# A change to a kernel

A Trainium2 kernel in raw Bass. Each change is traced through the code before it is run; then its result is given, and at the end why.

## The inputs

The reference program's inputs, by name, type and shape:

~~~text
L0_attn_x: float32 [8, 256, 128]
L0_attn_Wq: float32 [128, 128]
L0_attn_Wk: float32 [128, 128]
L0_attn_Wv: float32 [128, 128]
L0_attn_Wo: float32 [128, 128]
L0_attn_lq1: float32 [8]
L0_attn_lk1: float32 [8]
L0_attn_lq2: float32 [8]
L0_attn_lk2: float32 [8]
L0_ffn_Wr: float32 [128, 8]
L0_ffn_br: float32 [8]
L0_ffn_W1: float32 [8, 128, 512]
L0_ffn_b1: float32 [8, 512]
L0_ffn_g1: float32 [8, 512]
L0_ffn_be1: float32 [8, 512]
L0_ffn_W2: float32 [8, 512, 128]
L0_ffn_b2: float32 [8, 128]
L0_ffn_g2: float32 [8, 128]
L0_ffn_be2: float32 [8, 128]
~~~

## The kernel

This version passes the check below. Parts that the changes do not touch are left out, as marked.

~~~python
from contextlib import ExitStack
import math
import concourse.bass as bass
from concourse import mybir
F32 = mybir.dt.float32
BF16 = mybir.dt.bfloat16
I32 = mybir.dt.int32
U32 = mybir.dt.uint32
ALU = mybir.AluOpType
ACT = mybir.ActivationFunctionType
X = mybir.AxisListType.X
P = 128
BATCH, SEQ, DIM = 8, 256, 128
TOK = BATCH * SEQ
TT = TOK // P
NE, TOPK, FF = 8, 2, 512
FC = FF // P
SLOT_TILES = TOPK * TOK // P + NE - 1
PAIRS = (SLOT_TILES + 1) // 2
EPS = 1e-5
BIG = 3.0e38
HEADS, HD, SUB = 8, 8, 16
# ... lines 23 to 30 left out
ROW = DIM + 1
HALF = TT // 2
NOWHERE = 16384.0
def experts(eng, eid, n, count):
# ... lines 35 to 42 stand in the diff
    def begin(self, ins):
        ins.then_inc(self.sem, 1)
        self.n += 1
    def settle(self):
        self.eng.wait_ge(self.sem, self.n)
class LoopSteps:
    def __init__(self, eng, sem):
        self.eng, self.sem, self.base, self.n = eng, sem, 0, 0
    def start(self, base):
        self.base, self.n = base, 0
    def __call__(self, ins):
        ins.then_inc(self.sem, 1)
        self.n += 1
        self.eng.wait_ge(self.sem, self.base + self.n)
def build(nc, x, Wq, Wk, Wv, Wo, lq1, lk1, lq2, lk2, Wr, br, W1, b1, g1, be1, W2, b2, g2, be2, out, stages=("f1", "at", "f2")):
    with ExitStack() as ctx:
        def sb(name, shape, dt=F32):
            return ctx.enter_context(nc.sbuf_tensor(name, shape, dt))
        def sem(name):
# ... lines 62 to 67 left out
        xr_dram = nc.dram_tensor("xr_scratch", [NE * TOK + (NE - 1) * P, ROW], F32).ap()
        xs = sb("xs", [P, TT, DIM])
        row_buf = [sb(f"row_buf{i}", [P, HALF * TOPK * ROW]) for i in range(2)]
        xn = row_buf[0][:, 0:TT * DIM].rearrange("p (t d) -> p t d", d=DIM)
# ... lines 72 to 76 left out
        rows = early[0:96, 5632:5632 + P]
# ... lines 78 to 92 left out
        brb = sb("brb", [P, NE])
# ... lines 94 to 96 left out
        rows_of = [v[:].rearrange("p (t k w) -> p t k w", k=TOPK, w=ROW) for v in row_buf]
        ident = sb("ident", [P, P])
        ones = sb("ones", [P, P])
        iota_rep = sb("iota_rep", [P, P, 8], BF16)
        tcol16 = sb("tcol16", [P, TOPK * TT], BF16)
        ones16 = sb("ones16", [P, P], BF16)
        before = sb("before", [P, P], BF16)
        eps_c = sb("eps_c", [P, 1])
# ... lines 105 to 111 left out
        mv = sb("mv", [P, TT, 2])
        sdev = sb("sdev", [P, TT])
        rstd = sb("rstd", [P, TT])
        lg = sb("lg", [P, TT, NE])
# ... lines 116 to 120 left out
        picked = sb("picked", [P, TT, NE], BF16)
# ... lines 122 to 152 left out
        slot2 = hi_i
# ... lines 154 to 173 left out
        s_ld_x = sem("s_ld_x")
        s_ld_w = sem("s_ld_w")
        s_ld_w2 = sem("s_ld_w2")
        s_ld_w1 = sem("s_ld_w1")
        s_bc = sem("s_bc")
        s_ld_a = sem("s_ld_a")
        s_lam = sem("s_lam")
        s_const = sem("s_const")
        s_pool = sem("s_pool")
        s_dve = sem("s_dve")
        s_cols = sem("s_cols")
        s_colc = sem("s_colc")
        s_b1d = sem("s_b1d")
        s_w2g = sem("s_w2g")
        s_brb = sem("s_brb")
        s_wmix = sem("s_wmix")
        s_mixed = sem("s_mixed")
        s_w2c = sem("s_w2c")
        s_b2m = sem("s_b2m")
        s_be2x = sem("s_be2x")
        s_mask = sem("s_mask")
        s_out = sem("s_out")
        s_diag = sem("s_diag")
# ... lines 197 to 229 left out
        prob = early[:].rearrange("p (g s e) -> p g s e", g=HEADS, s=2)
# ... lines 231 to 238 left out
        a_names = ("wT wTc lam lame var rs xn xTp xTc proj qkv vc kcopy kTp kTc qTp qTc s smax mparts mTp mTc "
                   "st prob o oTv ot ow msq rms onorm oTp oTc res x2 vaug astep bstep dstep").split()
        A = {n: sem(f"at_{n}") for n in a_names}
        names = {"f1": "xnst oh slotp", "f2": "base pos sc"}
        common = ("mv sd xn xnTp xnTc lgp top gexp picked rankp slot eid "
                  "xg0 xg1 xg2 xg3 xTp xTc h relu bn mv1 sq1 hTp hTc A ya mv2 sq2 yz yf yst0 yst1 "
                  "dest yld0 yld1 pcomb comb lstep gsum gTp gTc be2 be2a")
# ... lines 246 to 252 stand in the diff
            return (b // 2 + b % 2) * ROWS
        def first_row(t, k):
            u = TOPK * t + k
            return sems["f1"][f"xg{u}"], 16 * len(range(u, SLOT_TILES, 4)) + 16
        def loads(b):
            ring = (sems["f2"]["yld0"], sems["f2"]["yld1"], sems["f1"]["dest"], s_ld_w2)
            return ring[b % 4], 16 * (b // 4 + 1) + (16 if b % 4 == 3 else 0)
        def moe_sync(sp, S, first):
            if first:
                sp.wait_ge(S["xn"], TT)
                sp.dma_start(xn_dram.rearrange("(p t) d -> p t d", p=P), xn).then_inc(S["xnst"], 16)
            if first:
                for p in range(PAIRS):
                    k = min(2, SLOT_TILES - 2 * p)
# ... lines 267 to 274 stand in the diff
                p = n // 2
                v = sp.value_load(addr[0:1, n:n + 1], min_val=0, max_val=(NE * TT + NE - 2) * P)
                if p >= 2:
                    sp.wait_ge(S["xTp"], p - 1)
                    sp.wait_ge(S["dest"], p - 1)
                sp.dma_start(xgw[:, n % 4, :], xr_dram[bass.ds(v, P), :]).then_inc(S[f"xg{n % 4}"], 16)
            sp.wait_ge(S["yst0"], 16 * PAIRS)
            sp.wait_ge(S["yst1"], 16 * (SLOT_TILES - PAIRS))
            rows_y = y_dram[YBASE:YBASE + TOPK * TOK, :].rearrange("(p a) d -> p a d", p=P)
            for b in LOAD_ORDER:
                loaded, full = loads(b)
                if b >= 4:
                    sp.wait_ge(loaded, full - 16)
                sp.dma_start(yk_last[:, 2 * b:2 * b + 2].rearrange("p t k d -> p (t k) d"), rows_y[:, 4 * b:4 * b + 4, :]).then_inc(loaded, 16)
# ... lines 289 to 320 stand in the diff
                    for j in tiles[p]:
                        n = 2 * p + j
                        last = pool.tensor_scalar(dest_u[:, n:n + 1], xgw[:, n % 4, DIM:ROW], spare[:, n:n + 1], None, ALU.min)
# ... lines 324 to 326 left out
                for p in range(PAIRS):
                    pool.wait_ge(S["dest"], p + 1)
                    pool.wait_ge(S["yf"], p + 1)
                    for j in tiles[p]:
                        pool.indirect_dma_start(out=y_dram, out_offset=bass.IndirectOffsetOnAxis(ap=dest_u[:, 2 * p + j:2 * p + j + 1], axis=0),
                                                in_=yo[:, p % 2, j, :], in_offset=None).then_inc(S[f"yst{p % 2}"], 16)
# ... lines 333 to 335 left out
            pool.wait_ge(S["xnst"], 16)
            pool.wait_ge(S["slot"], 1)
            def gather(n, u):
                pool.indirect_dma_start(out=xg[:, u, :], out_offset=None, in_=xn_dram,
                                        in_offset=bass.IndirectOffsetOnAxis(ap=slot_u[:, n:n + 1], axis=0)
                                        ).then_inc(S[f"xg{u}"], 16)
            tiles = [range(min(2, SLOT_TILES - 2 * p)) for p in range(PAIRS)]
            for n in range(4):
                gather(n, n)
            for p in range(2, 4):
# ... lines 346 to 355 stand in the diff
            pool.wait_ge(F["base"], 1)
# ... lines 357 to 364 stand in the diff
                act.wait_ge(S["lgp"], 1)
            act.copy(turned_slot(g), turn_bank(g)[:].rearrange("p (a b) -> p a b", a=4)).then_inc(S["xnTc"], 1)
        def routing_banks(d):
            rows_at, small = {BATCH - 2: (3, 4), BATCH - 1: (2, 1)}.get(d, (0, 1))
            small = bank[small]
            return bank[rows_at][:, 0:2 * P], small[:, 0:2 * NE], small[:, 2 * NE:4 * NE]
        def turned_batch(act, S, d):
            act.wait_ge(S["xnTp"], d + 1)
            if d >= 2:
                act.wait_ge(S["lgp"], d - 1)
            act.copy(xnT[:, d % 2, 0:2, :], routing_banks(d)[0].rearrange("p (a b) -> p a b", a=2)).then_inc(S["xnTc"], 1)
        def turn_batch(pe, S, d):
            pe.wait_ge(S["xn"], 2 * d + 2)
            for j in range(2):
                t = 2 * d + j
# ... lines 380 to 388 stand in the diff
        def batch_ranks(pe, S, d):
            pe.wait_ge(S["picked"], d + 1)
            o = routing_banks(d)[2]
            pe.matmul(o.rearrange("p (a e) -> p a e", a=2), ones16[:], picks[:, d, 0, None, :].to_broadcast([P, 2, NE]), start=True, stop=False)
            pe.matmul(o[:, NE:2 * NE], ones16[:], picks[:, d, 1, :], start=False, stop=False)
            pe.matmul(o, before[:], picks[:, d, 1:3, :].rearrange("p s e -> p (s e)"), start=False, stop=True).then_inc(S["rankp"], 1)
        def batch_best(dve, S, step, d):
            dve.wait_ge(S["lgp"], d + 1)
            o = routing_banks(d)[1]
            for j in range(2):
                step.begin(dve.max(best8[:, 2 * d + j, :], o[:, j * NE:(j + 1) * NE]))
        def batch_places(dve, S, step, d):
            o = routing_banks(d)[1]
            step.settle()
            for j in range(2):
                step.begin(dve.max_index(place8[:, 2 * d + j, :], best8[:, 2 * d + j, :], o[:, j * NE:(j + 1) * NE]))
        def batch_marks(dve, S, step, d):
            step.settle()
            if d == 0:
                dve.wait_ge(S["base"], 5)
            t2 = slice(2 * d, 2 * d + 2)
            shape = [P, TOPK, 2, NE]
            step(dve.tensor_tensor(oh[:, :, t2, :], place8[:, t2, 0:TOPK].rearrange("p t k -> p k t")[:, :, :, None].to_broadcast(shape),
                                   lo_iota[:, None, None, 0:NE].to_broadcast(shape), ALU.is_equal))
            dve.tensor_tensor(picks[:, d, 1:3, :], oh[:, 0, t2, :], oh[:, 1, t2, :], ALU.add).then_inc(S["picked"], 1)
            dve.wait_ge(S["picked"], d + 1)
            with nc.allow_low_precision(reason="whole numbers up to 128 are exact in bf16"):
                total = dve.tensor_reduce(picks[:, d + 1, 0, :], picks[:, d].rearrange("p s e -> p e s"), X, ALU.add)
            if d < BATCH - 1:
                step(total)
            else:
                total.then_inc(S["base"], 1)
        def batch_slots(dve, S, d):
            dve.wait_ge(S["rankp"], d + 1)
            t2 = slice(2 * d, 2 * d + 2)
            dve.tensor_tensor(gmix[:, :, t2, :], oh[:, :, t2, :],
                              routing_banks(d)[2].rearrange("p (a e) -> p a e", a=2)[:, None].to_broadcast([P, TOPK, 2, NE]),
                              ALU.mult).then_inc(S["pos"], 1)
            dve.wait_ge(S["pos"], 2 * d + 1)
            with nc.allow_low_precision(reason="one whole number and zeros"):
                dve.tensor_reduce(slot2[:].rearrange("p (k t) -> p k t", k=TOPK)[:, :, t2], gmix[:, :, t2, :], X, ALU.add).then_inc(S["pos"], 1)
# ... lines 430 to 441 left out
            last.then_inc(s_mixed, 1)
        def own_bias(act, a, b):
# ... lines 444 to 459 stand in the diff
                        act.copy(cols[:], bank[6][:, 0:96]).then_inc(s_colc, 1)
                        act.wait_ge(s_cols, 2)
# ... lines 462 to 468 stand in the diff
                act.wait_ge(s_ld_w2, 16)
                w2g = w2c[:].rearrange("p (a d) -> p a d", d=DIM)
# ... lines 471 to 490 left out
            def copy_xT(m, u, k=2):
                act.wait_ge(S["xTp"], m + 1)
                if not (isinstance(m, int) and m < 2):
                    act.wait_ge(S["h"], m - 1)
                act.activation(xT[:, u, 0:k, :], bank[0][:, 0:k * P].rearrange("p (j e) -> p j e", j=k), ACT.Copy, bias=1.0).then_inc(S["xTc"], 1)
# ... lines 496 to 501 left out
            def sqrt1(m, u, k=2):
                act.wait_ge(S["mv1"], m + 1)
                act.activation(sd1[:, u, 0:k], mv1[:, u, 0:k, 1], ACT.Sqrt, bias=eps_c[:]).then_inc(S["sq1"], 1)
            def sqrt2(m, u, k=2):
                act.wait_ge(S["mv2"], m + 1)
                act.activation(sd2[:, u, 0:k], mv2[:, u, 0:k, 1], ACT.Sqrt, bias=eps_c[:]).then_inc(S["sq2"], 1)
# ... lines 508 to 550 left out
            left = [min(2, max(0, SLOT_TILES - 2 * p)) for p in range(PAIRS + 2)]
# ... lines 552 to 557 left out
        def turn_rows(pe, S, g, first):
            pe.wait_ge(S["xn"], 4 * g + 4)
# ... lines 560 to 562 left out
        def logits(pe, S, g, first):
# ... lines 564 to 567 left out
            last.then_inc(S["lgp"], 1)
        def moe_tensor(pe, S, first):
            def keep_warm(n, bk):
                for _ in range(n):
                    pe.matmul(bank[bk][:], ones16[:], iota_rep[:, 0:64, :].rearrange("p a b -> p (a b)"), start=True, stop=True)
            if first:
# ... lines 574 to 576 left out
                pe.transpose(bank[6][:, 0:96], rows, ident[0:96, 0:96]).then_inc(s_cols, 1)
# ... lines 578 to 588 left out
                pe.wait_ge(S["picked"], 1)
# ... lines 590 to 596 left out
                for t in range(TT):
                    last = pe.matmul(bank[4][:, 0:NE], ones16[:], picked[:, t, :], start=(t == 0), stop=(t == TT - 1))
# ... lines 599 to 606 left out
                last.then_inc(S["slotp"], 1)
                hidden_weights(pe, range(6, 8))
                pe.wait_ge(s_colc, 2 + 6)
# ... lines 610 to 619 stand in the diff
            pe.transpose(bank[5][:, 0:P], gsum[:], ident[:]).then_inc(S["gTp"], 1)
            pe.wait_ge(S["eid"], 1)
            def turn_x(m, i, u, k=2):
                if not (isinstance(m, int) and m == 0):
                    pe.wait_ge(S["xTc"], m)
                for j in range(k):
                    pe.wait_ge(S[f"xg{2 * u + j}"], i * 16 + 16)
                    last = pe.transpose(bank[0][:, j * P:j * P + P], xg[:, 2 * u + j, :], ident[:])
                last.then_inc(S["xTp"], 1)
# ... lines 629 to 673 left out
            else:
# ... lines 675 to 679 left out
                last.then_inc(S["xTp"], 1)
# ... lines 681 to 696 left out
            left = [min(2, max(0, SLOT_TILES - 2 * p)) for p in range(PAIRS + 2)]
# ... lines 698 to 709 left out
        def row_stats(dve, S, a, b):
            for t in range(a, b):
                dve.bn_stats(stats[:, t, :], xs[:, t, :]).then_inc(S["lstep"], 1)
            for t in range(a, b):
                dve.wait_ge(S["lstep"], t + 1)
                dve.bn_aggr(mv[:, t, :], stats[:, t, :]).then_inc(S["mv"], 1)
        def row_norm(dve, S, step, a, b, n):
            dve.wait_ge(S["sd"], n)
            step(dve.reciprocal(rstd[:, a:b], sdev[:, a:b]))
            for t in range(a, b):
                dve.tensor_scalar(xn[:, t, :], xs[:, t, :], mv[:, t, 0:1], rstd[:, t:t + 1],
                                  ALU.subtract, ALU.mult).then_inc(S["xn"], 1)
        def moe_vector(dve, S, step, first):
            if first:
# ... lines 724 to 731 stand in the diff
                batch_slots(dve, S, BATCH - 1)
                tile_table(dve, S, step)
            else:
                first_routing(dve, S, step)
            gates(dve, S, step)
            if first:
                dve.wait_ge(A["lame"], 1)
                step(dve.tensor_tensor(neg_lam[:], lam_e[:, 1:2], lam_e[:, 0:1], ALU.subtract))
# ... lines 740 to 752 left out
        def tile_table(dve, S, step):
            one = lambda v: v[0:1]
            dve.tensor_tensor(mw[:], best8[:, :, 1], best8[:, :, 0], ALU.subtract).then_inc(S["top"], 1)
            dve.wait_ge(S["rankp"], BATCH + 1)
# ... lines 757 to 769 left out
            step(dve.scalar_tensor_tensor(at, eidf[:], float(TT), begun, ALU.mult, ALU.subtract))
# ... lines 771 to 773 left out
        def gates(dve, S, step):
            dve.wait_ge(S["gexp"], 1)
            step(dve.tensor_scalar(m12[:, 0, :], gden[:], 2.0, 2.0, ALU.mult, ALU.add))
            step(dve.reciprocal(gate[:, 0, :], m12[:, 0, :]))
            step(dve.tensor_tensor(gate[:, 1, :], gate[:, 0, :], gden[:], ALU.mult))
            for k in range(TOPK):
# ... lines 780 to 788 stand in the diff
                                  rstd[:, t:t + 1], ALU.subtract, ALU.mult).then_inc(S["xn"], 1)
        def first_routing(dve, S, step):
            row_stats(dve, S, 0, 4)
# ... lines 792 to 797 left out
            def choose(h):
                dve.wait_ge(S["lgp"], 2 * h + 2)
# ... lines 800 to 813 left out
            dve.tensor_tensor(picked[:], oh[:, 0], oh[:, 1], ALU.add).then_inc(S["picked"], 1)
            dve.tensor_tensor(mw[:], m12[:, 1, :], m12[:, 0, :], ALU.subtract).then_inc(S["top"], 1)
# ... lines 816 to 851 left out
            dve.tensor_scalar(slot_u[:], slot_i[:], TOPK * TOK - 1, 1, ALU.bitwise_and, ALU.logical_shift_right).then_inc(S["slot"], 1)
            pack_experts(dve, S, step)
        def expert_loop_vector(dve, S, first):
# ... lines 855 to 907 left out
            left = [min(2, max(0, SLOT_TILES - 2 * p)) for p in range(PAIRS + 2)]
# ... lines 909 to 933 left out
        def gate_diagonals(eng, tiles):
            eng.wait_ge(sems["f2"]["gsum"], 1)
# ... lines 936 to 978 left out
        def att_gpsimd(pool, S):
            def rows(b, ks):
                if ks[0] == 0 and b >= 3:
                    pool.wait_ge(S[f"yld{b % 2}"], landed(b) - ROWS)
                if ks[0] == 0 and b >= YRING:
                    pool.wait_ge(S["comb"], b - YRING + 1)
                if ks[0] == 1:
                    pool.wait_ge(S[f"yld{b % 2}"], landed(b) - ROWS // 2)
                for k in ks:
                    for t in (2 * b, 2 * b + 1):
                        c = k * TT + t
                        pool.indirect_dma_start(out=yk4[:, t % (2 * YRING), k, :], out_offset=None, in_=y_dram[0:SLOT_TILES * P, :],
                                                in_offset=bass.IndirectOffsetOnAxis(ap=posi[:, c:c + 1], axis=0)
                                                ).then_inc(first_row(t, k)[0] if b == 0 else S[f"yld{b % 2}"], 16)
            def combine(b):
                hold_pool(S[f"yld{b % 2}"], landed(b))
                y = yk4[:, 2 * (b % YRING):2 * (b % YRING) + 2, :, :]
                pool.tensor_tensor(y, y, gate[:, :, 2 * b:2 * b + 2].rearrange("p k t -> p t k")[:, :, :, None].to_broadcast([P, 2, TOPK, DIM]),
                                   ALU.mult).then_inc(S["pcomb"], 1)
                hold_pool(S["pcomb"], b * 2 + 1)
                pool.tensor_tensor(ysum[:], y[:, :, 0], y[:, :, 1], ALU.add).then_inc(S["pcomb"], 1)
                hold_pool(S["pcomb"], b * 2 + 2)
                x2 = xs[:, 2 * b:2 * b + 2, :]
                pool.tensor_tensor(x2, x2, ysum[:], ALU.add).then_inc(S["comb"], 1)
            def hold_pool(semaphore, n):
                pool.wait_ge(semaphore, n)
                pool.tensor_tensor(gpad[:, 1:2], eps_c[0:1, :], eps_c[0:1, :], ALU.add)
            F = sems["f2"]
            def batch_norm(d):
                a, b = 2 * d, 2 * d + 2
                pool.wait_ge(F["mv"], b)
                pool.tensor_scalar(sdev[:, a:b], mv[:, a:b, 1], EPS, None, ALU.add).then_inc(F["sd"], 1)
                pool.wait_ge(F["sd"], b - 1)
# ... lines 1012 to 1019 stand in the diff
            for t in range(BATCH + 3):
                A_, B_, C_, D_ = stages_of(t)
                if A_:
                    pool.wait_ge(A["var"], t + 1)
                    pool.tensor_tensor(ars[:], ave[:], neg_half[:, 0:2], ALU.pow).then_inc(A["rs"], 1)
                if t == 0:
                    rows(1, (0,))
                    rows(1, (1,))
                    pool.wait_ge(S["yld1"], landed(1))
# ... lines 1029 to 1056 stand in the diff
            for j, scale in ((0, HD ** -0.5), (3, 1.0 - LAMBDA_INIT)):
                act.activation(wqkvo[:, j], bank[5][:, j * P:(j + 1) * P], ACT.Copy, scale=scale)
            act.copy(wqkvo[:, 1:3], bank[5][:, P:3 * P].rearrange("p (a b) -> p a b", a=2)).then_inc(A["wTc"], 1)
            def turn(t, par):
                A_, B_, C_, D_ = stages_of(t)
# ... lines 1062 to 1066 left out
                def expo(g):
# ... lines 1068 to 1070 left out
                    low = 0 if B_ or g % 2 == 0 else 2
                    act.activation(prob[:, g], quad[:, low:low + 2, 0:3 * P], ACT.Exp).then_inc(A["prob"], 1)
# ... lines 1073 to 1075 left out
                def squares():
                    act.wait_ge(A["dstep"], d * D_STEPS + 3)
                    act.activation(osq, od[:], ACT.Square).then_inc(A["dstep"], 1)
# ... lines 1079 to 1089 stand in the diff
                    turned(qT, bank[5][:], "q", 0, b, 1 - par)
                if C_:
                    act.wait_ge(A["mTp"], c + 1)
                    act.copy(mxT[:], bank[7][:, 0:3 * P // 2].bitcast(BF16)).then_inc(A["mTc"], 1)
                if B_:
# ... lines 1095 to 1098 left out
                if A_:
                    act.wait_ge(A["xTp"], t + 1)
# ... lines 1101 to 1165 left out
        def att_tensor(pe):
            def keep_warm(n, bk=3):
                for _ in range(n):
                    pe.matmul(bank[bk][:], ones16[:], iota_rep[:, 0:64, :].rearrange("p a b -> p (a b)"), start=True, stop=True)
            F = sems["f2"]
            pe.wait_ge(sems["f1"]["ya"], PAIRS)
            pe.wait_ge(s_mask, NMASK)
# ... lines 1173 to 1183 left out
            def turn(t, par):
                A_, B_, C_, D_ = stages_of(t)
                b, c, d = t - 1, t - 2, t - 3
                kb, qb, kc, qc = kT[:, 1 - par], qT[:, 1 - par], kT[:, par], qT[:, par]
                def scores(n):
# ... lines 1189 to 1191 left out
                    if n >= free:
                        pe.wait_ge(A["smax"], b * 6 + n + 1 - free)
                    rows = [slice(64 * q, 64 * q + 64) for q in range(2)]
# ... lines 1195 to 1210 left out
                def scores_t(g):
                    free = 1 if B_ else 2
                    if g >= free:
                        pe.wait_ge(A["prob"], c * 8 + g + 1 - free)
# ... lines 1215 to 1227 left out
                def values(half):
                    pe.wait_ge(A["prob"], c * 8 + 4 * half + 4)
                    hs = [(vaug[:, par, 0, g, :], vaug[:, par, 1, g, :], prob[:, g], dict(tile_position=(0, 32 * (g % 4))),
# ... lines 1231 to 1233 left out
                        pe.matmul(o[:, :, 0:P], v0, pr[:, :, 0:P], start=True, stop=True, **at)
                    for v0, v1, pr, at, o in hs:
                        pe.matmul(o[:, :, P:2 * P], v0, pr[:, :, P:2 * P], start=True, stop=False, **at)
# ... lines 1237 to 1242 stand in the diff
                        for r in range(4):
                            last = pe.transpose(bank[bk][:, r * P:r * P + P], oTs[:, r // 2, r % 2, u * P:u * P + P], ident[:])
                    last.then_inc(A["ot"], 1)
                if C_:
                    pe.wait_ge(A["mparts"], t - 1)
                    for j, u in enumerate((0, 1, 1)):
                        last = pe.transpose(bank[7][:].bitcast(BF16)[:, j * P:j * P + P], mpart[:, u, :], ident16[:])
                    last.then_inc(A["mTp"], 1)
                if B_:
# ... lines 1252 to 1256 left out
                if B_:
                    pe.wait_ge(A["kTc"], t * 2)
                    pe.wait_ge(A["qTc"], t * 2 - 1)
                    scores(0)
                for g in range(1, HEADS + 1):
                    if C_ and g < HEADS:
# ... lines 1263 to 1268 stand in the diff
                        scores(g - 1)
                    if C_ and g == 4:
                        pe.wait_ge(A["vaug"], t - 1)
                        if D_:
                            pe.wait_ge(A["ow"], d + 1)
                        if t >= 4:
                            pe.wait_ge(F["xnTc"], t - 3)
                    if C_ and g == 8 and t >= 4:
                        pe.wait_ge(F["pos"], 2 * (t - 4) + 1)
                    if A_ and g == 7:
                        if t == 1:
                            keep_warm(13, 0)
# ... lines 1281 to 1285 left out
                    if A_ and g == 8:
                        if B_:
                            pe.wait_ge(A["smax"], b * 6 + 6)
                        turn8(q6, 0, bank[5][:]).then_inc(A["qTp"], 1)
                        turn8(k6, 1, bank[6][:]).then_inc(A["kTp"], 1)
                    if A_ and g == 1:
                        pe.wait_ge(A["xn"], t + 1)
                        for u in range(2):
                            last = pe.transpose(bank[7][:, u * P:u * P + P], axn[:, u, :], ident[:])
                        last.then_inc(A["xTp"], 1)
                    if t >= 4 and g == 1:
                        pe.wait_ge(A["ow"], t - 3 if t == BATCH + 2 else t - 2)
                        turn_batch(pe, F, t - 4)
                    if A_ and g in (2, 3):
# ... lines 1300 to 1303 left out
                    if t == 0 and g == 4:
                        keep_warm(18)
                    if D_ and g == 5:
                        if A_:
                            pe.wait_ge(A["vc"], t * 2 + 2)
                        pe.wait_ge(A["onorm"], d + 1)
# ... lines 1310 to 1316 stand in the diff
                        for u in range(2):
# ... lines 1318 to 1325 stand in the diff
            def early_combine(b):
                S = sems["f1"]
                if b:
                    dve.wait_ge(S["yld1"], landed(1))
                for k in range(TOPK):
                    for t in range(2 * b, 2 * b + 2):
# ... lines 1332 to 1335 left out
                        last = dve.scalar_tensor_tensor(xs[:, t, :], yk4[:, t, k, :], gate[:, k, t:t + 1], xs[:, t, :], ALU.mult, ALU.add)
# ... lines 1337 to 1339 left out
            F = sems["f2"]
            dve.wait_ge(sems["f1"]["be2a"], 4)
            early_combine(0)
            def statistics(a):
                for u in range(2):
                    dve.bn_stats(ast[:, u, :], xs[:, bass.ds(a * 2 + u, 1), :]).then_inc(A["astep"], 1)
                    a_step.n += 1
                dve.wait_ge(A["astep"], a_step.base + a_step.n)
# ... lines 1348 to 1351 left out
                dve.wait_ge(A["astep"], a_step.base + a_step.n)
                dve.tensor_scalar(ave[:], amv[:, :, 1], EPS, None, ALU.add).then_inc(A["var"], 1)
            def norm(a):
# ... lines 1355 to 1358 left out
                last.then_inc(A["xn"], 1)
            qk2 = qk.rearrange("p a u e -> p a (u e)")
            def split(a, j):
# ... lines 1362 to 1365 left out
                else:
                    dve.wait_ge(A["astep"], a_step.base + a_step.n)
                    dve.tensor_tensor(qk2, qk2, part[:, 0], ALU.subtract).then_inc(A["astep"], 1)
                    a_step.n += 2
            def pieces(a):
                if not (isinstance(a, int) and a == 0):
                    dve.wait_ge(A["qTc"], a * 2)
                dve.wait_ge(A["astep"], a_step.base + a_step.n)
# ... lines 1374 to 1381 left out
            def row_max(b, n):
# ... lines 1383 to 1386 left out
                dve.tensor_reduce(mx[:, c:c + 2 * per].rearrange("p (a q) -> p q a", q=2),
                                  quad[:, low:low + 2, :].rearrange("p q (a e) -> p q a e", a=per), X, ALU.max
                                  ).then_inc(A["smax"], 1)
            def max_parts(b):
                if not (isinstance(b, int) and b == 0):
                    dve.wait_ge(A["mTc"], b)
                dve.wait_ge(A["smax"], b * 6 + 6)
# ... lines 1394 to 1399 left out
                dve.tensor_tensor(pj[2], mxv, pj[1], ALU.subtract).then_inc(A["mparts"], 1)
            def weigh(d):
# ... lines 1402 to 1406 left out
                dve.tensor_tensor(ow[:], obs[:, :, :, 0:VD], rsum[:, :, :, None].to_broadcast([P, 2, SUB, VD]), ALU.mult).then_inc(A["ow"], 1)
            def outputs(d):
# ... lines 1409 to 1412 left out
                dve.wait_ge(A["dstep"], d_step.base + d_step.n)
# ... lines 1414 to 1417 left out
            def rms(d):
# ... lines 1419 to 1421 left out
                dve.tensor_tensor(odv, odv, orr[:, :, None].to_broadcast([P, 2 * HEADS, VD]), ALU.mult).then_inc(A["onorm"], 1)
            def residual(d):
                dve.wait_ge(A["res"], d + 1)
                x2 = xs[:, bass.ds(d * 2, 2), :]
                dve.tensor_tensor(x2, x2, bank[7][:, 2 * P:4 * P].rearrange("p (a e) -> p a e", e=DIM), ALU.add).then_inc(A["x2"], 1)
            def turn(t, par):
                A_, B_, C_, D_ = stages_of(t)
                b, d = t - 1, t - 3
                a_step.start(t * A_STEPS)
                b_step.start(b * B_STEPS)
                d_step.start(d * D_STEPS)
# ... lines 1433 to 1442 stand in the diff
                    norm(t)
                if B_:
# ... lines 1445 to 1447 left out
                if B_:
                    row_max(b, 1)
                if routed is not None:
                    batch_best(dve, F, step, routed)
                if B_:
                    row_max(b, 2)
                if routed is not None:
# ... lines 1455 to 1459 left out
                if B_:
                    row_max(b, 3)
                if A_:
                    split(t, 1)
                if routed is not None:
                    batch_marks(dve, F, step, routed)
                if B_:
                    row_max(b, 4)
                if A_:
                    pieces(t)
                if t == 0:
# ... lines 1471 to 1480 stand in the diff
                    row_max(b, 5)
                    max_parts(b)
                if A_:
                    assert a_step.n == A_STEPS, a_step.n
                if B_:
                    assert b_step.n == B_STEPS, b_step.n
                if D_:
                    assert d_step.n == D_STEPS + (t == BATCH + 2), d_step.n
            turns(dve, turn)
            dve.wait_ge(A["x2"], BATCH)
# ... lines 1491 to 1500 left out
        def hidden_weights(pe, experts_):
# ... lines 1502 to 1504 left out
            for e in experts_:
# ... lines 1506 to 1509 left out
                pe.matmul(b[:], ones16[:], b1p[:, e * FF:(e + 1) * FF], start=False, stop=True).then_inc(s_cols, 1)
# ... lines 1511 to 1538 left out
        def _(sp):
            sp.dma_start(xs[:], x.rearrange("b (u p) d -> p (b u) d", p=P)).then_inc(s_ld_x, 16)
            sp.dma_start(wrs[:], Wr).then_inc(s_ld_w, 16)
            sp.dma_start(rows[0:32, :], g1.rearrange("a (c p) -> (a c) p", p=P)).then_inc(s_ld_w, 16)
            sp.dma_start(rows[32:64, :], be1.rearrange("a (c p) -> (a c) p", p=P)).then_inc(s_ld_w, 16)
            sp.dma_start(rows[64:96, :], b1.rearrange("a (c p) -> (a c) p", p=P)).then_inc(s_ld_w, 16)
            sp.dma_start(b1s, b1.rearrange("a (c p) -> (a c) p", p=P)).then_inc(s_ld_w, 16)
            sp.wait_ge(s_const, N_IDENT)
            sp.dma_start(wmix[16:17, :], b2.rearrange("(o a) d -> o (a d)", o=1)).then_inc(s_ld_w, 16)
            sp.dma_start(be2r[:], be2).then_inc(s_ld_w, 16)
            sp.dma_start(w1s[:].rearrange("p (a f) -> p a f", a=NE), W1.rearrange("a p f -> p a f")).then_inc(s_ld_w1, 16)
            sp.dma_start(w2s[:].rearrange("p a c d -> p (a c) d"), W2.rearrange("a (c p) d -> p (a c) d", p=P)).then_inc(s_ld_w2, 16)
            for j, w in enumerate((Wq, Wk, Wv, Wo)):
                sp.dma_start(wrow[:, j, :], w).then_inc(s_ld_a, 16)
            for k in sems:
                moe_sync(sp, sems[k], k == list(sems)[0])
            sp.wait_ge(s_out, 16 * BATCH)
        @block.gpsimd
        def _(pool):
# ... lines 1558 to 1563 left out
            pool.tensor_copy(rep8[:].rearrange("p (t a) -> p t a", a=NE), ident[0:NE, None, 0:NE].to_broadcast([NE, TT, NE])).then_inc(s_const, 1)
            pool.memset(eps_c[:], EPS).then_inc(s_const, 1)
            pool.dma_start(brb[:], br.rearrange("(o a) -> o a", o=1).to_broadcast([P, NE])).then_inc(s_brb, 16)
            pool.dma_start(g2b[:], g2.rearrange("(o a) d -> o (a d)", o=1).to_broadcast([P, NE * DIM])).then_inc(s_bc, 16)
# ... lines 1568 to 1574 left out
            pool.tensor_tensor(mask16[:], ident[0:16, 0:NE], ident[0:16, NE:2 * NE], ALU.add).then_inc(s_const, 1)
            pool.tensor_scalar(cmat, ident[:], float(P), -1.0, ALU.mult, ALU.add).then_inc(s_const, 1)
# ... lines 1577 to 1583 left out
            pool.iota(first_w[:], pattern=[[-1, NE]], base=NE, **io).then_inc(s_const, 1)
            st(pool.iota(lo_iota[:], pattern=[[1, P]], base=0, **io))
            st(pool.iota(tcol[:], pattern=[[1, TOPK], [TOPK, TT]], base=0, **io))
            pool.iota(tile_iota[:], pattern=[[1, 48]], base=0, **io).then_inc(s_const, 1)
# ... lines 1588 to 1597 left out
            pool.wait_ge(sems["f1"]["xn"], TT)
# ... lines 1599 to 1615 left out
            moe_gpsimd(pool, sems["f1"], True)
            att_gpsimd(pool, sems["f1"])
            moe_gpsimd(pool, sems["f2"], False)
# ... lines 1619 to 1634 left out
            moe_vector(dve, sems["f1"], step, True)
            att_vector(dve, step)
            moe_vector(dve, sems["f2"], step, False)
            combine_vector(dve, sems["f2"])
# ... lines 1639 to 1657 left out
~~~

## The check

Each version is built for the chip and then run in the instruction-level simulator with its race detector on. The run must end, and the outputs must be finite and agree with the reference within bounds. A version can fail by a data race, a semaphore race, a deadlock, NaN or inf, wrong values, a read of memory that it has not written, or a refusal by the build. The simulator fills memory that was never written with NaN and refuses most reads of bytes that still belong to an earlier tile.

## Change 1, to the kernel above

~~~diff
--- before.py
+++ after.py
@@ -35,8 +35,8 @@
     v = eng.value_load(eid[0:1, bass.ds(n, 1)], min_val=0, max_val=NE ** PACK - 1)
     return [(v >> (3 * k)) & (NE - 1) for k in range(count)]
 class Steps:
-    def __init__(self, eng, sem):
-        self.eng, self.sem, self.n = eng, sem, 0
+    def __init__(self, eng, sem, n=0):
+        self.eng, self.sem, self.n = eng, sem, n
     def __call__(self, ins):
         self.begin(ins)
         self.settle()
@@ -246,7 +246,7 @@
         sems = {k: {n: sem(f"{k}_{n}") for n in f"{names[k]} {common}".split()} for k in stages if k != "at"}
         block = ctx.enter_context(nc.Block())
         N_IDENT, N_REP, N_EPS, N_MASK, N_CENTER, N_ROWS, NCONST = 1, 2, 3, 5, 6, 12, 16
-        NMASK = 18
+        NMASK, NBIAS = 18, 10
         ROWS = 16 * 2 * TOPK
         EMPTIED = 16 + 16 * (NE + 1)
         def landed(b):
@@ -267,8 +267,11 @@
                     sp.wait_ge(S["yf"], p + 1)
                     sp.dma_start(y_dram[2 * p * P:(2 * p + k) * P, :].rearrange("(j p) d -> p j d", p=P), yo[:, p % 2, 0:k, :]
                                  ).then_inc(S[f"yst{p % 2}"], 16)
-                empty_rows(sp, sems["f2"])
+                    if p % 2 == 1 and p // 2 <= NE:
+                        empty_rows(sp, sems["f2"], p // 2)
                 return
+            for d in range(BATCH - 2):
+                second_copies(sp, S, d)
             sp.wait_ge(S["slot"], 1)
             sp.wait_ge(S["sc"], 16 * TOPK * TT)
             for n in range(SLOT_TILES):
@@ -289,32 +292,39 @@
             for b in STORE_ORDER:
                 sp.wait_ge(S["comb"], COMBINED[b])
                 sp.dma_start(out[b].rearrange("(u p) d -> p u d", p=P), xs[:, 2 * b:2 * b + 2, :]).then_inc(s_out, 16)
-        def empty_rows(sp, S):
+        def empty_rows(sp, S, e):
             sp.wait_ge(S["base"], 2)
-            for e in range(NE + 1):
-                sp.wait_ge(A["xn"], 2 + e // 2)
-                n = TT if e < NE else NE - 1
-                sp.dma_start(xr_dram[e * TOK:e * TOK + n * P, :].rearrange("(p c) w -> p (c w)", p=P), row_buf[1][:, 0:n * ROW]
-                             ).then_inc(sems["f1"]["xnst"], 16)
+            n = TT if e < NE else NE - 1
+            sp.dma_start(xr_dram[e * TOK:e * TOK + n * P, :].rearrange("(p c) w -> p (c w)", p=P), row_buf[1][:, 0:n * ROW]
+                         ).then_inc(sems["f1"]["xnst"], 16)
+        def second_copies(sp, S, d):
+            sp.wait_ge(S["xn"], 2 * d + 2)
+            r = rows_of[d // 4][:, 2 * (d % 4):2 * (d % 4) + 2, :, 0:DIM]
+            sp.dma_start(r[:, :, 1, :], r[:, :, 0, :]).then_inc(sems["f1"]["xnst"], 16)
         def row_numbers(pool, half):
             return pool.iota(rows_of[half][:, :, :, DIM], pattern=[[TOPK, HALF], [1, TOPK]], base=YBASE + TOPK * HALF * half,
                              channel_multiplier=TOPK * TT, allow_small_or_imprecise_dtypes=True)
-        def scatter(pool, S, d):
-            pool.wait_ge(S["pos"], 2 * d + 2)
-            pool.wait_ge(S["xn"], 2 * d + 2)
-            if d == 0:
+        def scatter(pool, S, t):
+            pool.wait_ge(S["pos"], 2 * (t // 2) + 2)
+            pool.wait_ge(S["xn"], t + 1)
+            if t == 0:
                 pool.wait_ge(sems["f1"]["xnst"], EMPTIED)
-            for t in (2 * d, 2 * d + 1):
-                for k in range(TOPK):
-                    c = k * TT + t
-                    pool.indirect_dma_start(out=xr_dram, out_offset=bass.IndirectOffsetOnAxis(ap=slot2[:, c:c + 1], axis=0),
-                                            in_=rows_of[t // HALF][:, t % HALF, k, :], in_offset=None).then_inc(S["sc"], 16)
+            if t == HALF:
+                pool.wait_ge(S["base"], 6)
+            for k in range(TOPK):
+                if k and t < 12:
+                    pool.wait_ge(sems["f1"]["xnst"], EMPTIED + 16 * (t // 2 + 1))
+                c = k * TT + t
+                pool.indirect_dma_start(out=xr_dram, out_offset=bass.IndirectOffsetOnAxis(ap=slot2[:, c:c + 1], axis=0),
+                                        in_=rows_of[t // HALF][:, t % HALF, k, :], in_offset=None).then_inc(S["sc"], 16)
         def moe_gpsimd(pool, S, first):
             if not first:
-                scatter(pool, S, 6)
-                scatter(pool, S, 7)
+                scatter(pool, S, 12)
+                pool.wait_ge(S["lgp"], BATCH)
+                for t in (13, 14, 15):
+                    scatter(pool, S, t)
                 tiles = [range(min(2, SLOT_TILES - 2 * p)) for p in range(PAIRS)]
-                pool.wait_ge(S["base"], 5)
+                pool.wait_ge(S["base"], 3)
                 def numbers(p):
                     for j in tiles[p]:
                         pool.wait_ge(S[f"xg{2 * (p % 2) + j}"], 16 * (p // 2 + 1))
@@ -346,10 +356,6 @@
                 pool.wait_ge(S["xTp"], p - 1)
                 for j in tiles[p]:
                     gather(2 * p + j, 2 * (p % 2) + j)
-            for p in range(PAIRS - 4):
-                pool.wait_ge(S["xTp"], p + 3)
-                for j in tiles[p + 4]:
-                    gather(2 * p + 8 + j, 2 * (p % 2) + j)
             F = sems["f2"]
             pool.wait_ge(s_colc, 2 + NE)
             pool.memset(row_buf[1][:], 0.0).then_inc(F["base"], 1)
@@ -357,8 +363,27 @@
             pool.memset(row_buf[1][:].rearrange("p (c w) -> p c w", w=ROW)[:, :, DIM], NOWHERE).then_inc(F["base"], 1)
             pool.iota(spare, pattern=[[P, 40]], base=YBASE + TOPK * TOK, channel_multiplier=1,
                       allow_small_or_imprecise_dtypes=True).then_inc(F["base"], 1)
+            for p in range(PAIRS - 4):
+                pool.wait_ge(S["xTp"], p + 3)
+                for j in tiles[p + 4]:
+                    gather(2 * p + 8 + j, 2 * (p % 2) + j)
             row_numbers(pool, 0).then_inc(F["base"], 1)
             pool.tensor_scalar(picks[:, 0, 0, :], lo_iota[:, 0:NE], float(TT), None, ALU.mult).then_inc(F["base"], 1)
+            bias_rows(pool)
+            pool.wait_ge(S["xnst"], EMPTIED)
+            row_numbers(pool, 1).then_inc(F["base"], 1)
+        def bias_rows(pool):
+            st = Steps(pool, s_mask, NMASK)
+            left, parts = lg[:, 0, :], picked
+            st(pool.tensor_copy(parts[:, 0, :], brb[:]))
+            st(pool.tensor_tensor(left, brb[:], parts[:, 0, :], ALU.subtract))
+            st(pool.tensor_copy(parts[:, 1, :], left))
+            st(pool.tensor_tensor(left, left, parts[:, 1, :], ALU.subtract))
+            st(pool.tensor_copy(parts[:, 2, :], left))
+            for j in range(3):
+                st(pool.tensor_scalar(parts[:, j, :], parts[:, j, :], ident[:, j:j + 1], None, ALU.mult))
+            st(pool.tensor_tensor(parts[:, 3, :], parts[:, 0, :], parts[:, 1, :], ALU.add))
+            st(pool.tensor_tensor(parts[:, 3, :], parts[:, 3, :], parts[:, 2, :], ALU.add))
         def turned_rows(act, S, g, first):
             act.wait_ge(S["xnTp"], g + 1)
             if g == 3:
@@ -380,9 +405,11 @@
                 last = pe.transpose(routing_banks(d)[0][:, j * P:(j + 1) * P], rows_of[t // HALF][:, t % HALF, 0, 0:DIM], ident[:])
             last.then_inc(S["xnTp"], 1)
         def batch_logits(pe, S, d):
+            if d == 0:
+                pe.wait_ge(s_mask, NMASK + NBIAS)
             pe.wait_ge(S["xnTc"], d + 1)
             o = routing_banks(d)[1]
-            pe.matmul(o.rearrange("p (a e) -> p a e", a=2), ones[0:1, :], brb[0:1, None, :].to_broadcast([1, 2, NE]), start=True, stop=False)
+            pe.matmul(o.rearrange("p (a e) -> p a e", a=2), ones16[0:3, :], picked[0:3, 3:4, :].to_broadcast([3, 2, NE]), start=True, stop=False)
             for j in range(2):
                 last = pe.matmul(o[:, j * NE:(j + 1) * NE], xnT[:, d % 2, j, :], wrs[:], start=False, stop=(j == 1))
             last.then_inc(S["lgp"], 1)
@@ -444,16 +471,17 @@
             for t in range(a, b):
                 last = act.activation(be2x[:, t, :], be2p[:], ACT.Copy, scale=own_t[:, t:t + 1])
             last.then_inc(s_be2x, 1)
+        def deviations(act, S, g, n=2):
+            a, b = n * g, n * g + n
+            act.wait_ge(S["mv"], b)
+            act.activation(sdev[:, a:b], mv[:, a:b, 1], ACT.Sqrt, bias=eps_c[:]).then_inc(S["sd"], 1)
         def moe_scalar(act, S, first):
             if first:
                 act.activation(spad, eps_c[:], ACT.Sqrt)
-            def deviations(a, b):
-                act.wait_ge(S["mv"], b)
-                act.activation(sdev[:, a:b], mv[:, a:b, 1], ACT.Sqrt, bias=eps_c[:]).then_inc(S["sd"], 1)
             if first:
-                deviations(0, 4)
+                deviations(act, S, 0, 4)
                 for g in range(1, 4):
-                    deviations(4 * g, 4 * g + 4)
+                    deviations(act, S, g, 4)
                     turned_rows(act, S, g - 1, first)
                     if g == 1:
                         act.wait_ge(s_cols, 1)
@@ -462,7 +490,7 @@
                         act.copy(be2p[:], bank[7][:, 0:DIM]).then_inc(s_colc, 1)
                 turned_rows(act, S, 3, first)
             else:
-                deviations(TT - 2, TT)
+                deviations(act, S, BATCH - 1)
                 turned_batch(act, S, BATCH - 1)
             if first:
                 hidden_weights_back(act, range(0, 3))
@@ -610,10 +638,11 @@
                 weight_sums(pe, 1, range(FC))
             else:
                 turn_batch(pe, S, BATCH - 1)
+                keep_warm(1, 6)
                 batch_logits(pe, S, BATCH - 1)
-                keep_warm(5, 6)
+                keep_warm(4, 6)
                 batch_ranks(pe, S, BATCH - 1)
-                pe.wait_ge(S["base"], 6)
+                pe.wait_ge(S["base"], 7)
                 pe.matmul(bank[5][:, 0:NE], ones16[:], picks[:, BATCH, 0, :], start=True, stop=True).then_inc(S["rankp"], 1)
                 keep_warm(24, 6)
             pe.wait_ge(S["gsum"], 1)
@@ -724,8 +753,7 @@
                 dve.wait_ge(s_ld_x, 16)
             if not first:
                 row_stats(dve, S, TT - 2, TT)
-                batch_slots(dve, S, BATCH - 2)
-                last_norm(dve, S, step)
+                late_norm(dve, S, step, BATCH - 1)
                 batch_best(dve, S, step, BATCH - 1)
                 batch_places(dve, S, step, BATCH - 1)
                 batch_marks(dve, S, step, BATCH - 1)
@@ -780,9 +808,9 @@
                 step(dve.tensor_tensor(gmix[:, k], oh[:, k], gate[:, k, :, None].to_broadcast([P, TT, NE]), ALU.mult))
             dve.tensor_tensor(gsum[:], gmix[:, 0].rearrange("p t a -> p (t a)"), gmix[:, 1].rearrange("p t a -> p (t a)"),
                               ALU.add).then_inc(S["gsum"], 1)
-        def last_norm(dve, S, step):
-            a, b = TT - 2, TT
-            dve.wait_ge(S["sd"], 2 * BATCH - 1)
+        def late_norm(dve, S, step, d):
+            a, b = 2 * d, 2 * d + 2
+            dve.wait_ge(S["sd"], BATCH - 2 + d)
             step(dve.reciprocal(rstd[:, a:b], sdev[:, a:b]))
             for t in range(a, b):
                 dve.tensor_scalar(rows_of[1][:, t % HALF, :, 0:DIM], xs[:, t, None, :].to_broadcast([P, TOPK, DIM]), mv[:, t, 0:1],
@@ -1012,8 +1040,8 @@
                 pool.tensor_tensor(rstd[:, a:b], sdev[:, a:b], neg_half[:, 0:2], ALU.pow).then_inc(F["sd"], 1)
                 pool.wait_ge(F["sd"], b)
                 for t in range(a, b):
-                    pool.tensor_scalar(rows_of[t // HALF][:, t % HALF, :, 0:DIM], xs[:, t, None, :].to_broadcast([P, TOPK, DIM]),
-                                       mv[:, t, 0:1], rstd[:, t:t + 1], ALU.subtract, ALU.mult).then_inc(F["xn"], 1)
+                    pool.tensor_scalar(rows_of[t // HALF][:, t % HALF, 0, 0:DIM], xs[:, t, :], mv[:, t, 0:1], rstd[:, t:t + 1],
+                                       ALU.subtract, ALU.mult).then_inc(F["xn"], 1)
             pool.wait_ge(S["yst0"], 8 * PAIRS)
             pool.wait_ge(S["yst1"], 8 * PAIRS)
             rows(0, (0, 1))
@@ -1029,28 +1057,33 @@
                     rows(2, (0,))
                 if t == 1:
                     rows(2, (1,))
-                if t >= 4:
+                if 4 <= t <= BATCH + 1:
                     batch_norm(t - 4)
-                if 2 <= t < BATCH - 2:
+                if 2 <= t < 4:
                     rows(t + 2, (0,))
-                if A_ and 0 < t < 4:
+                for r in SCATTERED[0].get(t, ()):
+                    scatter(pool, F, r)
+                if A_ and t not in (0, BATCH - 1):
                     pool.wait_ge(A["xn"], t + 1)
                     combine(t + 1)
                 if D_ and t != BATCH + 2:
                     pool.wait_ge(A["msq"], t - 2)
                     pool.tensor_tensor(orr[:], oms[:], neg_half[:, 0:2 * HEADS], ALU.pow).then_inc(A["rms"], 1)
-                if 4 <= t < BATCH - 1:
-                    pool.wait_ge(A["xn"], t + 1)
-                    combine(t + 1)
                 if t == 1:
                     rows(3, (0,))
+                if 4 <= t < BATCH - 2:
+                    rows(t + 2, (0,))
+                for n, r in enumerate(SCATTERED[1].get(t, ())):
+                    if n and B_:
+                        pool.wait_ge(A["smax"], (t - 1) * 6 + 5)
+                    elif n:
+                        pool.wait_ge(A["prob"], (t - 2) * 8 + 7)
+                    scatter(pool, F, r)
                 if 1 <= t < BATCH - 2:
+                    if t >= 4:
+                        pool.wait_ge(A["smax"], (t - 1) * 6 + 5)
                     rows(t + 2, (1,))
-                if t == BATCH - 2:
-                    pool.wait_ge(S["xnst"], EMPTIED)
-                    row_numbers(pool, 1)
-                for d in {6: (0,), 7: (1, 2), 8: (3,), 9: (4,), 10: (5,)}.get(t, ()):
-                    scatter(pool, F, d)
+        SCATTERED = ({7: (2,), 8: (5,), 9: (8,), 10: (11,)}, {6: (0, 1), 7: (3, 4), 8: (6, 7), 9: (9, 10)})
         def att_scalar(act):
             act.activation(spad, eps_c[:], ACT.Exp)
             act.wait_ge(A["wT"], 1)
@@ -1079,11 +1112,12 @@
                 F = sems["f2"]
                 if t == BATCH + 2:
                     act.activation(spad, eps_c[:], ACT.Sqrt)
+                    deviations(act, F, 6)
                 if D_:
                     half_values(1, d)
                 if t == BATCH + 2:
+                    turned_batch(act, F, 6)
                     squares()
-                    turned_batch(act, F, 6)
                     act.wait_ge(A["msq"], BATCH)
                     act.activation(orr[:], oms[:], ACT.Sqrt).then_inc(A["rms"], 1)
                 if B_:
@@ -1237,6 +1271,8 @@
                     for v0, v1, pr, at, o in hs:
                         last = pe.matmul(o[:, :, P:2 * P], v1, pr[:, :, 2 * P:3 * P], start=False, stop=True, **at)
                     last.then_inc(A["o"], 1)
+                if t == BATCH + 2:
+                    keep_warm(3, 6)
                 if D_:
                     pe.wait_ge(A["oTv"], d * 2 + 2)
                     for u, bk in enumerate((0, 1)):
@@ -1263,6 +1299,8 @@
                         scores_t(g)
                     if t >= 4 and g == 3:
                         batch_logits(pe, F, t - 4)
+                        if t == BATCH + 2:
+                            keep_warm(6, 6)
                     if B_ and 1 < g < 7:
                         if g == 3:
                             pe.wait_ge(A["qTc"], t * 2)
@@ -1310,7 +1348,7 @@
                         for u in range(2):
                             last = pe.transpose(bank[7][:, u * P:u * P + P], od[:, u].rearrange("p a e -> p (a e)"), ident[:])
                         last.then_inc(A["oTp"], 1)
-                    if 4 <= t <= BATCH + 1 and g == 6:
+                    if t >= 4 and g == 6:
                         batch_ranks(pe, F, t - 4)
                     if D_ and g == 6:
                         pe.wait_ge(A["oTc"], d + 1)
@@ -1318,8 +1356,7 @@
                             last = pe.matmul(bank[7][:, (2 + u) * P:(3 + u) * P], oT[:, u * P:u * P + P], wqkvo[:, 3, :], start=True, stop=True)
                         last.then_inc(A["res"], 1)
                         if t == BATCH + 2:
-                            batch_ranks(pe, F, 6)
-                            keep_warm(8, 6)
+                            keep_warm(10, 6)
             turns(pe, turn)
         def att_vector(dve, step):
             a_step, b_step, d_step = (LoopSteps(dve, A[n]) for n in ("astep", "bstep", "dstep"))
@@ -1433,10 +1470,12 @@
                 if A_:
                     dve.wait_ge(sems["f1"]["comb"], t + 1)
                     statistics(t)
-                routed = t - 4 if 4 <= t <= BATCH + 1 else None
+                routed = t - 4 if t >= 4 else None
                 if t >= 4:
                     dve.wait_ge(A["x2"], t - 3)
                     row_stats(dve, F, 2 * (t - 4), 2 * (t - 4) + 2)
+                if t == BATCH + 2:
+                    late_norm(dve, F, step, 6)
                 if D_:
                     weigh(d)
                 if A_:
@@ -1471,10 +1510,6 @@
                     early_combine(1)
                 if routed is not None:
                     batch_slots(dve, F, routed)
-                if t == BATCH + 2:
-                    batch_best(dve, F, step, t - 4)
-                    batch_places(dve, F, step, t - 4)
-                    batch_marks(dve, F, step, t - 4)
                 if D_:
                     residual(d)
                 if B_:
~~~

### Trace

1. The diff in order:
- `Steps` takes a starting count `n`. `NBIAS = 10` is new.
- `empty_rows` issues one block per odd p, and its `A["xn"]` waits go.
- `second_copies` adds six SBUF-to-SBUF DMAs on f1 `xnst`.
- `scatter` goes per tile; k=1 waits on `xnst`, and t=8 waits for `base` 6.
- f2 moe_gpsimd scatters 12 to 15 and waits for `base` 3.
- The f1 gathers for p+4 move after the `row_buf[1]` memsets. `bias_rows` writes `picked` and `lg`. `row_numbers(1)` moves here.
- `batch_logits` takes its bias from `picked` in bf16.
- `deviations` is shared; batch 6 gets one on ACT.
- PE waits for `base` 7, and warmers move on bank 6.
- `late_norm(d)` waits for `sd` at `BATCH - 2 + d`.
- Pool `batch_norm` stops at t=9 and writes only copy 0. Scatters and combines are re-placed.
- Batch 6 joins the ordinary DVE and PE turn.

2. `empty_rows`: SLOT_TILES = 32 + 7 = 39 and PAIRS = 20. Odd p = 1, 3, ..., 17 gives e = 0..8, which is nine DMAs; p = 19 gives 9 > NE and is skipped. `xnst` reaches 16 + 144 = 160 = EMPTIED. The first waits for `base` 2, which Pool raises after its own `xnst` 16 wait. The count agrees.

3. Could Pool's wait for EMPTIED at the end of f1 hang? It needs SP at p=17, hence `yf` 18. All f1 gathers up to p=19 were issued before that wait, so the expert loop can go on. The memset's wait `s_colc >= 10` now precedes the gathers for p >= 4; it needs hidden weights 6 and 7. PE issues those after `slotp`, ahead of the expert loop; the ACT lines that return them are partly left out. No printed cycle appears.

4. `base` in f2: memset 1, NOWHERE 2, spare 3, `row_numbers(0)` 4, picks 5, `row_numbers(1)` 6, then the last DVE total gives 7. PE waits for 7, `scatter(8)` for 6, `batch_marks(0)` for 5, and the spare reader for 3. All agree.

5. `bias_rows`: ten `st` calls (copy, subtract, copy, subtract, copy, three masks, two adds) bring `s_mask` from 18 to 28, as PE waits. Masking with `ident[:, j]` leaves part j on partition j, so `picked[0:3, 3:4, :]` holds the three bf16 parts. The ones16 rows sum them, with K=3 on both operands and a [3,2,8] broadcast. These are SBUF operands, legal on Pool. The old f1 readers of `picked` and `lg` precede `slot`, which Pool waited for. This closes.

6. `second_copies`: d=0 copies `rows_of[0][:, 0:2, 0]` to k=1, and d=5 copies `rows_of[1][:, 2:4]`. The slices match `t % HALF`. Tiles 12 to 15 get both copies from `late_norm`, so `t < 12` is the right bound. DMA d raises `xnst` to 160 + 16(d+1) only if its predecessors have finished. Scatter 0 runs at t=6, after Pool has done `batch_norm` 0, 1 and 2, so `xn` is 6 and SP may have issued three copies. Is 176 then proof of copy 0? The Trainium skill's DMA page says that completion is not FIFO and that two DMAs in flight on one semaphore can fill each other's count. SP has no guard here such as `sp.wait_ge(loaded, full - 16)`. On the chip this is a weak wait; whether the checker treats one queue's DMAs as ordered is not shown. It stays open as a possible semaphore race.

7. The `sd` count in f2. Pool's `batch_norm(d)` increments twice: the add `.then_inc(F["sd"], 1)`, then the pow, with `wait_ge(F["sd"], b - 1)` between them, b = 2d+2. By hand: d=0 gives 1, 2; d=3 gives 7, 8; d=5 gives 11, 12. The guard `4 <= t <= BATCH + 1` ends Pool's part at t=9, d=5, so `sd` is 12.

8. At t=10, ACT runs `deviations(act, F, 6)`: it waits for `mv` 14, writes `sdev[:, 12:14]`, and `sd` becomes 13. Batch 7 does the same in moe_scalar, giving 14. DVE should thus see 13 and 14.

9. DVE's wait is `dve.wait_ge(S["sd"], BATCH - 2 + d)`. With BATCH = 8, d=6 gives 12 and d=7 gives 13. Was the old line consistent? Pool then did d = 0..6, 14 counts, ACT made 15, and the wait was 2*8-1 = 15. So the old wait covered ACT's write, and the new one is one short.

10. Does anything else order the read? At t=10 DVE does `row_stats` (raising `mv` to 14) and at once `late_norm(dve, F, step, 6)`, whose first instruction is `dve.reciprocal(rstd[:, 12:14], sdev[:, 12:14])`. ACT starts its Sqrt only after that same `mv` 14, so the write is caused by DVE's preceding instructions. No DVE wait between them refers to ACT's result. `sd` 12 was reached in turn 9 by Pool. The reciprocal therefore reads `sdev` unordered against the Sqrt, and would likely find the f1 values. The same holds for d=7: 13 comes from batch 6's Sqrt, while batch 7's write of `sdev[:, 14:16]` makes 14.

11. Remaining places. `xn` reaches 12 from Pool, then 14 and 16 from DVE, matching `turn_batch` waits of 2d+2 and `scatter`'s t+1. The scatters cover 0..11 once each: (0,1), (2,3,4), (5,6,7), (8,9,10), (11). `combine(t+1)` runs for t = 1..6, the same set as before. `batch_slots(6)` at t=10 follows the ranks at g == 6. Warmers on bank 6 at t=10 meet no A-stage user of that bank. Batch 6's routing banks are 3 and 4; part of bank 4's use is left out.

12. Weighing: the `sdev` read is unordered on every schedule, in both late batches. The `xnst` wait comes earlier, but its flagging depends on how the checker treats DMAs of one queue. The forecast is a data race on `sdev` between ACT's Sqrt and DVE's reciprocal, with a semaphore race on `xnst` as the second candidate.

Verdict before the run: it fails with a data race (chance of passing: 4 in 100).

### Result

The version failed with a semaphore race.

~~~text
SemaphoreRace: Pool (I-1300) waits for semaphore $162 f1_xnst >= 176, which can be met by SP (I-128) (incremented it to 176) and also by SP (I-132) (incremented it to 208): on hardware the wait may pass after either.
~~~

## Trying a fix

Step 6 found this: 176 is copy d=0 (I-128), 208 is copy d=2 (I-132), issued before the first lands. SP must wait for each predecessor, which covers every Pool wait. Steps 7 to 10 found the `sd` wait one short; 13 and 14 are needed.

~~~diff
--- before.py
+++ after.py
@@ -300,4 +300,5 @@
         def second_copies(sp, S, d):
             sp.wait_ge(S["xn"], 2 * d + 2)
+            sp.wait_ge(sems["f1"]["xnst"], EMPTIED + 16 * d)
             r = rows_of[d // 4][:, 2 * (d % 4):2 * (d % 4) + 2, :, 0:DIM]
             sp.dma_start(r[:, :, 1, :], r[:, :, 0, :]).then_inc(sems["f1"]["xnst"], 16)
@@ -811,5 +812,5 @@
         def late_norm(dve, S, step, d):
             a, b = 2 * d, 2 * d + 2
-            dve.wait_ge(S["sd"], BATCH - 2 + d)
+            dve.wait_ge(S["sd"], BATCH - 1 + d)
             step(dve.reciprocal(rstd[:, a:b], sdev[:, a:b]))
             for t in range(a, b):
~~~

SP now issues copy d only after `xnst` has reached 160 + 16d, so increments of later copies follow those that Pool counts. DVE waits for `sd` 13 and 14, which ACT reaches from `mv` 14 and 16, raised before DVE waits, so no cycle appears. Both totals are attainable. The main risk is a second fault in batch 6 or in the re-placed scatters, since the run stopped at Pool's first copy wait. Chance of passing: 77 in 100.

The patched version passed the check.

The run confirms that the two waits together satisfy the check; nothing ran on a chip. The SP wait cures the `xnst` race and gives up overlap among the six copies. One idle semaphore per copy, reused with its count shifted as `loads(b)` reuses `s_ld_w2`, would also do, so "SP must wait" is too strong. "issued before the first lands" is a possible order, not an observed one. No run tested the `sd` hunk alone, so its necessity rests on the count.

## Why change 1 failed

The rule is from the DMA page of the Trainium skill: a DMA's engines finish independently, and two DMAs in flight on one semaphore can fill each other's count. An intermediate total then names no particular DMA. A chip could be harmed too (not run): copy 0 may be incomplete when the k = 1 scatter starts, and stale row bytes would go to `xr_dram`.

Before the change no such count existed. Pool's `batch_norm` wrote both copies with one broadcast `tensor_scalar`, and `xnst` was awaited only at totals that no later DMA in flight could fill. The nine DMAs of `empty_rows` still meet that condition.

For `sdev`, where nothing else orders the read, the wait on `sd` must count the producer's own increment. The old `last_norm` waited for 15, which included ACT's Sqrt.

The trace in hindsight. Step 6 reached the real fault, quoted the rule and found no guard, then left it open because the checker's view of one queue "is not shown". Step 12 ranked it below `sdev` on that ground, although it had noted that the `xnst` wait comes earlier. The page it cited denies FIFO completion per issuing engine, and the printed SP code guards its own shared ring with `sp.wait_ge(loaded, full - 16)`. Both pointed to a failure at scatter 0 in turn 6, four turns before `late_norm(dve, F, step, 6)`.

The count in steps 7 to 10 holds, and the patched version no longer has that fault: `BATCH - 1 + d` gives 13 and 14.

To carry over. When a change puts several DMAs on one semaphore and a reader waits for an intermediate multiple of 16, check that every DMA which that count leaves out is issued after the wait itself, or after the DMAs that it counts have completed. DMAs inside the count may be in flight together. Being issued from one queue does not supply that order.
